# Issue pacing and completion semaphores of the embedding-row gathers, with the Vector and Scalar waits that consume them

A Trainium2 kernel in raw Bass, reviewed for correctness before it was run.

## The reference

~~~python
import numpy as np
import jax
import jax.numpy as jnp
def _softmax(x, axis=-1):
    return jax.nn.softmax(x, axis=axis)
def _gelu(x):
    return jax.nn.gelu(x, approximate=True)
def _silu(x):
    return jax.nn.silu(x)
def _sigmoid(x):
    return jax.nn.sigmoid(x)
def _layernorm(x, axis=-1, eps=1e-05):
    m = jnp.mean(x, axis=axis, keepdims=True)
    v = jnp.var(x, axis=axis, keepdims=True)
    return (x - m) / jnp.sqrt(v + eps)
def _scatter_add(tgt, idx, src, axis=0):
    return tgt.at[idx].add(src)
def _segment_sum(src, seg, n):
    return jax.ops.segment_sum(src, seg, n)
kernel_name = 'mk_rec_standalone_d1_rec_r8_114307'
def setup_inputs(seed: int=0):
    np.random.seed(seed)
    _w = jnp.asarray
    def _rec_inputs():
        import jax
        import jax.numpy as jnp
        _rk = jax.random.key(seed)
        r_ds_input = -0.00338568 + 1.0005 * jax.random.normal(jax.random.fold_in(_rk, 1), (2048, 13), jnp.float32)
        r_sp_input = jnp.stack([jax.random.randint(jax.random.fold_in(jax.random.fold_in(_rk, 2), 0), (2048,), 2, 12500, jnp.int32), jax.random.randint(jax.random.fold_in(jax.random.fold_in(_rk, 2), 1), (2048,), 1, 99999, jnp.int32), jax.random.randint(jax.random.fold_in(jax.random.fold_in(_rk, 2), 2), (2048,), 0, 12500, jnp.int32), jax.random.randint(jax.random.fold_in(jax.random.fold_in(_rk, 2), 3), (2048,), 5, 12500, jnp.int32), jax.random.randint(jax.random.fold_in(jax.random.fold_in(_rk, 2), 4), (2048,), 20, 99993, jnp.int32), jax.random.randint(jax.random.fold_in(jax.random.fold_in(_rk, 2), 5), (2048,), 0, 99993, jnp.int32), jax.random.randint(jax.random.fold_in(jax.random.fold_in(_rk, 2), 6), (2048,), 2, 99999, jnp.int32), jax.random.randint(jax.random.fold_in(jax.random.fold_in(_rk, 2), 7), (2048,), 2, 99995, jnp.int32), jax.random.randint(jax.random.fold_in(jax.random.fold_in(_rk, 2), 8), (2048,), 0, 99999, jnp.int32), jax.random.randint(jax.random.fold_in(jax.random.fold_in(_rk, 2), 9), (2048,), 2, 99986, jnp.int32), jax.random.randint(jax.random.fold_in(jax.random.fold_in(_rk, 2), 10), (2048,), 4, 99999, jnp.int32), jax.random.randint(jax.random.fold_in(jax.random.fold_in(_rk, 2), 11), (2048,), 15, 99999, jnp.int32), jax.random.randint(jax.random.fold_in(jax.random.fold_in(_rk, 2), 12), (2048,), 0, 99989, jnp.int32), jax.random.randint(jax.random.fold_in(jax.random.fold_in(_rk, 2), 13), (2048,), 5, 99990, jnp.int32), jax.random.randint(jax.random.fold_in(jax.random.fold_in(_rk, 2), 14), (2048,), 2, 99996, jnp.int32), jax.random.randint(jax.random.fold_in(jax.random.fold_in(_rk, 2), 15), (2048,), 3, 99994, jnp.int32), jax.random.randint(jax.random.fold_in(jax.random.fold_in(_rk, 2), 16), (2048,), 0, 99998, jnp.int32), jax.random.randint(jax.random.fold_in(jax.random.fold_in(_rk, 2), 17), (2048,), 13, 99998, jnp.int32), jax.random.randint(jax.random.fold_in(jax.random.fold_in(_rk, 2), 18), (2048,), 10, 12498, jnp.int32), jax.random.randint(jax.random.fold_in(jax.random.fold_in(_rk, 2), 19), (2048,), 0, 99999, jnp.int32), jax.random.randint(jax.random.fold_in(jax.random.fold_in(_rk, 2), 20), (2048,), 0, 99995, jnp.int32), jax.random.randint(jax.random.fold_in(jax.random.fold_in(_rk, 2), 21), (2048,), 1, 99998, jnp.int32), jax.random.randint(jax.random.fold_in(jax.random.fold_in(_rk, 2), 22), (2048,), 1, 99997, jnp.int32), jax.random.randint(jax.random.fold_in(jax.random.fold_in(_rk, 2), 23), (2048,), 2, 99989, jnp.int32), jax.random.randint(jax.random.fold_in(jax.random.fold_in(_rk, 2), 24), (2048,), 6, 12500, jnp.int32), jax.random.randint(jax.random.fold_in(jax.random.fold_in(_rk, 2), 25), (2048,), 2, 99995, jnp.int32)], axis=1)
        return (r_ds_input, r_sp_input)
    r_ds_input, r_sp_input = _rec_inputs()
    def _L0_rec_setup():
        import jax, jax.numpy as jnp
        import numpy as np
        B = 2048
        DS_DIM = 13
        SP_DIM = 26
        NUM_CATS = 12500
        EMBED_DIM = 32
        HID = [256, 128]
        key = jax.random.key(seed)
        ks = jax.random.split(key, 12)
        ds_input = jax.random.normal(ks[0], (B, DS_DIM), dtype=jnp.float32)
        sp_input = jax.random.randint(ks[1], (B, SP_DIM), 0, NUM_CATS, dtype=jnp.int64)
        xav = float(np.sqrt(2.0 / (NUM_CATS + EMBED_DIM)))
        emb_tables = jax.random.normal(ks[2], (SP_DIM, NUM_CATS, EMBED_DIM), dtype=jnp.float32) * xav
        lin_tables = jax.random.normal(ks[3], (SP_DIM, NUM_CATS, 1), dtype=jnp.float32) * 0.02
        lin_w = jax.random.normal(ks[4], (1, DS_DIM), dtype=jnp.float32) * 0.1
        lin_b = jnp.zeros((1,), dtype=jnp.float32)
        d0 = EMBED_DIM + DS_DIM
        w1 = jax.random.normal(ks[5], (HID[0], d0), dtype=jnp.float32) * float(np.sqrt(1.0 / d0))
        b1 = jnp.zeros((HID[0],), dtype=jnp.float32)
        w2 = jax.random.normal(ks[6], (HID[1], HID[0]), dtype=jnp.float32) * float(np.sqrt(1.0 / HID[0]))
        b2 = jnp.zeros((HID[1],), dtype=jnp.float32)
        fw = jax.random.normal(ks[7], (1, HID[1]), dtype=jnp.float32) * float(np.sqrt(1.0 / HID[1]))
        fb = jnp.zeros((1,), dtype=jnp.float32)
        return {'ds_input': ds_input, 'sp_input': sp_input, 'emb_tables': emb_tables, 'lin_tables': lin_tables, 'lin_w': lin_w, 'lin_b': lin_b, 'w1': w1, 'b1': b1, 'w2': w2, 'b2': b2, 'fw': fw, 'fb': fb}
    _L0_rec_all = _L0_rec_setup()
    _L0_rec_in = {k: v for k, v in _L0_rec_all.items() if k in ('emb_tables', 'lin_tables', 'lin_w', 'lin_b', 'w1', 'b1', 'w2', 'b2', 'fw', 'fb')}
    del _L0_rec_all
    return {'r_ds_input': r_ds_input, 'r_sp_input': r_sp_input, 'L0_rec_emb_tables': _L0_rec_in['emb_tables'], 'L0_rec_lin_tables': _L0_rec_in['lin_tables'], 'L0_rec_lin_w': _L0_rec_in['lin_w'], 'L0_rec_lin_b': _L0_rec_in['lin_b'], 'L0_rec_w1': _L0_rec_in['w1'], 'L0_rec_b1': _L0_rec_in['b1'], 'L0_rec_w2': _L0_rec_in['w2'], 'L0_rec_b2': _L0_rec_in['b2'], 'L0_rec_fw': _L0_rec_in['fw'], 'L0_rec_fb': _L0_rec_in['fb']}
def reference(r_ds_input, r_sp_input, L0_rec_emb_tables, L0_rec_lin_tables, L0_rec_lin_w, L0_rec_lin_b, L0_rec_w1, L0_rec_b1, L0_rec_w2, L0_rec_b2, L0_rec_fw, L0_rec_fb):
    import jax
    import jax.numpy as jnp
    def _L0_rec_ref(ds_input, sp_input, emb_tables, lin_tables, lin_w, lin_b, w1, b1, w2, b2, fw, fb):
        import jax, jax.numpy as jnp
        import numpy as np
        B = 2048
        DS_DIM = 13
        SP_DIM = 26
        NUM_CATS = 12500
        EMBED_DIM = 32
        HID = [256, 128]
        F = emb_tables.shape[0]
        fidx = jnp.arange(F)[None, :]
        sp_emb = emb_tables[fidx, sp_input]
        lin_vals = lin_tables[fidx, sp_input, 0]
        lin_output = ds_input @ lin_w.T + lin_b + jnp.sum(lin_vals, axis=1, keepdims=True)
        s = jnp.sum(sp_emb, axis=1)
        bi_pooled = 0.5 * (s * s - jnp.sum(sp_emb * sp_emb, axis=1))
        x = jnp.concatenate([bi_pooled, ds_input], axis=1)
        h = jax.nn.relu(x @ w1.T + b1)
        h = jax.nn.relu(h @ w2.T + b2)
        out = jax.nn.sigmoid(h @ fw.T + fb + lin_output)
        return out
    y = _L0_rec_ref(r_ds_input, r_sp_input, L0_rec_emb_tables, L0_rec_lin_tables, L0_rec_lin_w, L0_rec_lin_b, L0_rec_w1, L0_rec_b1, L0_rec_w2, L0_rec_b2, L0_rec_fw, L0_rec_fb)
    return y
_drawn_inputs = setup_inputs
def setup_inputs(seed=0):
    import zlib
    import numpy as np
    out = dict(_drawn_inputs(seed))
    spreads = {'L0_rec_b1': (0.0, 0.356), 'L0_rec_b2': (0.0, 0.1)}
    factors = {'L0_rec_emb_tables': 8.0}
    for name, (base, spread) in spreads.items():
        noise = np.random.default_rng([zlib.crc32(name.encode()), seed]).standard_normal(out[name].shape)
        drawn = base * np.exp(spread * noise) if base else spread * noise
        out[name] = jnp.asarray(drawn.astype(out[name].dtype))
    for name, factor in factors.items():
        out[name] = (out[name] * factor).astype(out[name].dtype)
    return out
~~~

## The kernel before

This version passed the check below.

Parts that the change does not touch are left out, as marked.

~~~python
import itertools
import concourse.bass as bass
from concourse import mybir
from contextlib import ExitStack
def build_deep_fm(nc, cats, dense_rows, dense_cols, first, sparse, cols, table, tabs, w1x, w2t, b2c, fwc, linw, out):
    fp32 = mybir.dt.float32
    bf16 = mybir.dt.bfloat16
    fp16 = mybir.dt.float16
    f32r = mybir.dt.float32r
    i32 = mybir.dt.int32
    ALU = mybir.AluOpType
    ACT = mybir.ActivationFunctionType
    AX = mybir.AxisListType
    P = 128
    X, B = w1x.shape[0], dense_rows.shape[1]
    TILES = B // P
    F = sparse.shape[1] // TILES
    ROWS = table.shape[0] // F
    CATS = cats
    APART_BY = (ROWS - CATS) // 127
    W = table.shape[1]
    E = W - 1
    H1 = w1x.shape[1]
    H2 = w2t.shape[1]
    HC = H1 // P
    MMF = tabs.shape[0]
    J, CHUNKS = 14, 7
    CS = J * W
    TW = CHUNKS * CS
    assert tabs.shape[2] == TW
    TB = 4
    N = TB * P
    BLOCKS = TILES // TB
    SUMMED = MMF - 1
    A0, B0 = 2 * TB, TILES - 2
    PEF = [MMF if A0 <= t < A0 + TB or t >= B0 else SUMMED for t in range(TILES)]
    GF = [F - PEF[t] for t in range(TILES)]
    GMAX = max(GF)
    SQ, SUM, BOTH = slice(0, E), slice(E, 2 * E), slice(E, E + W)
    LIN = slice(2 * E, 2 * E + 1)
    X_PAIRS, X_LIN, X_DENSE = slice(0, E), slice(E, W), slice(W, X)
    X_SQ, X_END, X_LAST_LIN = slice(2 * E, 3 * E), slice(0, 3 * E), slice(3 * E, 3 * E + 1)
    X_GAP = slice(E, 2 * E)
    V = E + W
    D = linw.shape[1]
    RING = 4
    SLOTS = 3 * CHUNKS
    R = MMF * TILES
    FIRST_ACT = 2
    SINGLE = 5
    def casts_until(f, k):
        return CHUNKS * f + (k + 1 if f < MMF - 1 else min(k, SINGLE) + 1)
    MUL, SHIFT = 293, 12
    assert all(h * MUL >> SHIFT == h // J for h in range(J * CHUNKS))
    JOBS = [(f, b * TB) for f in range(SUMMED) for b in range(BLOCKS)] + [(SUMMED, A0), (SUMMED, B0)]
    NJ = len(JOBS)
    SIZE = [TB] * (NJ - 1) + [2]
    PAIR = [sum(SIZE[:j]) // 2 for j in range(NJ)]
    PAIRS = sum(SIZE) // 2
    CANDS = 3
    DVE_GATES = [3, 2, 2, 2, 2] + [3] * (NJ - 9) + [2] * 4
    ACT_GATES = [CHUNKS - n for n in DVE_GATES]
    DVE_UNTIL = [sum(DVE_GATES[:j]) for j in range(NJ + 1)]
    ACT_UNTIL = [sum(ACT_GATES[:j]) for j in range(NJ + 1)]
    FIRST_OF = [min(j for j, (g, t) in enumerate(JOBS) if g == f) for f in range(MMF)]
    SUMMED_OF = [JOBS.index((SUMMED - 1, b * TB)) for b in range(BLOCKS)]
    APART = [t for t in range(TILES) if PEF[t] > SUMMED]
    CHUNK_AT = {(FIRST_OF[f - 1] + c // 2, c % 2): [(f, c)] for f in range(1, MMF - 1) for c in range(CHUNKS)}
    CHUNK_AT[0, 1][:0] = CHUNK_AT.pop((0, 0))
    LAST_AT = {(FIRST_OF[MMF - 2] + c // 4, c % 4): c for c in range(SINGLE)}
    LAST_CAST = FIRST_OF[MMF - 2] + 2
    TILE_AT = {2 * t + 2: t for t in range(TILES - 5)}
    TILE_AT[NJ - 7] = TILES - 5
    TILE_IN = {NJ - 4: TILES - 4, NJ - 3: TILES - 3}
    LAST = TILES - 1
    SPLIT = GF[LAST] - 5
    END_PARTS = [range(SPLIT, GF[LAST] - 2), range(GF[LAST] - 2, GF[LAST] - 1), range(GF[LAST] - 1, GF[LAST])]
    def gathered_until(t):
        return 16 * sum(GF[u] for u in range(t % RING, t + 1, RING))
    def codes_until(j):
        return 16 * (j // 3 + (j % 3 == 2))
    TURN, L1A, L1B, L2, L3 = range(5)
    AT = {(0, 6): TURN, (1, 6): L1A, (2, 2): L1B, (3, 0): L2, (3, 5): L3}
    GROUPS = [range(0, TB), range(TB, 2 * TB), range(B0 - 2, B0), range(A0, A0 + TB), range(B0, B0 + 1), range(B0 + 1, TILES)]
    PAIR_G, A_G, E_G, F_G = range(2, 6)
    HIDDEN = {SUMMED_OF[0] + 2: 0, SUMMED_OF[1] + 2: 1}
    AT_A = {(2, 3): TURN, (2, 6): L1A, (3, 1): L1B, (3, 4): L2}
    HALVES = (0, 4)
    AHEAD = 400
    LET_OF = [[30, 30, 30, 440, 40, 40, 40, 340]] + [[135, 101] * TB] * (NJ - 5) + [[175] * 8, [175] * 8, [150] * 8, [280] * 4]
    LET = [0] + list(itertools.accumulate(itertools.chain.from_iterable(LET_OF)))
    assert len(LET) == 1 + sum(SIZE) * len(HALVES)
    assert AHEAD + LET[-1] > 100 * sum(GF)
    def begun_until(n):
        return min(h for h in range(len(LET)) if AHEAD + LET[h] > 100 * n)
    COLS = [slice(g[0] % TB * P, g[-1] % TB * P + P) for g in GROUPS]
    SAMPLES = [slice(g[0] * P, g[-1] * P + P) for g in GROUPS]
    codes_dram = nc.dram_tensor("codes_dram", (R, P), fp16).ap()
    ctx = ExitStack()
    with ctx:
        def sb(name, shape, dt=fp32):
            return ctx.enter_context(nc.sbuf_tensor(name, shape, dt))
        def pb(name, shape, dt=fp32):
            return ctx.enter_context(nc.psum_tensor(name, shape, dt))
        def sem(name):
            return ctx.enter_context(nc.semaphore(name))
# ... lines 107 to 117 left out
        row_idx = sb("row_idx", [P, TILES * F], i32)
        rows = [sb(f"rows{k}", [P, GMAX * W]) for k in range(RING)]
        squares = sb("squares", [P, GMAX * E])
        sums = sb("sums", [P, 2, V])
        end_rows = sb("end_rows", [P, GF[LAST] - SPLIT, V])
        col_raw = sb("col_raw", [R, P], i32)
        col_wrap = sb("col_wrap", [R, P], i32)
        col_hi = sb("col_hi", [R, P], i32)
        col_code = sb("col_code", [R, P], fp16)
        codes = [sb(f"codes{k}", [P, N], fp16) for k in range(3)]
        distance = sb("distance", [P, max(ACT_GATES), N], bf16)
        gates = sb("gates", [P, SLOTS, N], f32r)
        key_i = sb("key_i", [P, 2, CHUNKS], i32)
# ... lines 131 to 168 left out
        TOTAL = [bank_b, bank_b, bank_b, bank_a, bank_b, bank_b]
# ... lines 170 to 172 left out
        YP = [bank_b, bank_b, bank_b, end[1][:, 1, :], bank_a, bank_a]
# ... lines 174 to 194 left out
        high_shown = sem("high_shown")
        low_made = sem("low_made")
        key_spread = sem("key_spread")
        key_copied = sem("key_copied")
        distance_made = sem("distance_made")
        dve_gates = sem("dve_gates")
        act_gates = sem("act_gates")
        half_tile_begun = sem("half_tile_begun")
        half_matched = sem("half_matched")
        first_matched = sem("first_matched")
        dense_summed = sem("dense_summed")
        lin_added = sem("lin_added")
        gates_used = sem("gates_used")
        picked = sem("picked")
        pick_summed = sem("pick_summed")
        picks_squared = sem("picks_squared")
        picks_reduced = sem("picks_reduced")
        last_squared = sem("last_squared")
        gathered = [sem(f"gathered{k}") for k in range(RING)]
        gathered_end = [sem(f"gathered_end{k}") for k in range(3)]
        end_squared = sem("end_squared")
        squared = sem("squared")
        reduced = sem("reduced")
        folded = sem("folded")
        sums_squared = sem("sums_squared")
        lin_copied = sem("lin_copied")
        x_made = sem("x_made")
        h1_done = sem("h1_done")
        h1_made = [sem(f"h1_made{c}") for c in range(HC)]
        h2_done = sem("h2_done")
        h2_made = sem("h2_made")
        y_done = sem("y_done")
        y_summed = sem("y_summed")
        y_made = sem("y_made")
        stored = [sem(f"stored{k}") for k in range(2)]
        block = ctx.enter_context(nc.Block(no_gpsimd_drain=True))
        @block.sync
        def _(sp):
# ... lines 233 to 264 left out
            for m in range(len(GROUPS)):
                sp.wait_ge(y_made, m + 1)
                sp.dma_start(out[SAMPLES[m], :].rearrange("n o -> o n"),
                             y_last if m == F_G else y[:, m % 2, COLS[m]]).then_inc(stored[m % 2], 16)
            sp.wait_ge(stored[0], 16 * 3)
            sp.wait_ge(stored[1], 16 * 3)
        @block.gpsimd
        def _(pool):
            pool.iota(field_base[:, :], pattern=[[ROWS, F]], base=0, channel_multiplier=0).then_inc(made_ids, 1)
            pool.iota(last_row_i[:, :], pattern=[[1, 1]], base=CATS - 1, channel_multiplier=APART_BY).then_inc(made_ids, 1)
            pool.iota(key_i[:, 0, :], pattern=[[P, CHUNKS]], base=0, channel_multiplier=1).then_inc(made_ids, 1)
            pool.iota(key_i[:, 1, :], pattern=[[-P, CHUNKS]], base=0, channel_multiplier=-1).then_inc(made_ids, 1)
            pool.iota(sub_i[:, :], pattern=[[1, J]], base=0, channel_multiplier=0).then_inc(made_ids, 1)
            pool.memset(ident[:, :], 0.0).then_inc(made_ident, 1)
            pool.wait_ge(made_ident, 1)
            pool.affine_select(out=ident[:, :], in_=ident[:, :], compare_op=ALU.not_equal, fill=1.0,
                               base=0, pattern=[[-1, P]], channel_multiplier=1).then_inc(made_ident, 1)
            for t in range(TILES):
                if t < 2:
                    pool.wait_ge(idx_set, t + 1)
                if t >= RING:
                    pool.wait_ge(reduced, 2 * (t - RING + 1))
                pool.nop(nofuse=True)
                for g in range(GF[t]):
                    n = sum(GF[:t]) + g
                    if begun_until(n) > 0:
                        pool.wait_ge(half_tile_begun, begun_until(n))
                        pool.nop(nofuse=True)
                    at = t * F + F - GF[t] + g
                    to, landed = rows[t % RING][:, g * W:(g + 1) * W], gathered[t % RING]
                    if t == LAST and g >= SPLIT:
                        to, landed = end_rows[:, g - SPLIT, BOTH], gathered_end[max(0, g - END_PARTS[0][-1])]
                    pool.indirect_dma_start(
                        out=to, out_offset=None, in_=table[:, :],
                        in_offset=bass.IndirectOffsetOnAxis(ap=row_idx[:, at:at + 1], axis=0),
                    ).then_inc(landed, 16)
        @block.vector
        def _(dve):
            def first_rows():
                nc.vector.tensor_scalar(first_wrap[:, :], first_raw[:, :], 0, CATS, ALU.is_lt, ALU.mult).then_inc(key_step, 1)
                dve.wait_ge(key_step, 2)
                nc.vector.scalar_tensor_tensor(first_wrap[:, :], first_raw[:, :], last_row[:, 0:1], first_wrap[:, :], ALU.min,
                                               ALU.add).then_inc(key_step, 1)
                dve.wait_ge(key_step, 3)
                nc.vector.scalar_tensor_tensor(row_idx[:, 0:F], first_wrap[:, 0:F], 0, field_base[:, :], ALU.max,
                                               ALU.add).then_inc(idx_set, 1)
                nc.vector.tensor_scalar(key_cat[:, :], first_wrap[:, F:], 0, CATS - 1, ALU.max, ALU.min).then_inc(key_step, 1)
                dve.wait_ge(key_step, 4)
                nc.vector.tensor_scalar(key_hi[:, :], key_cat[:, :], 7, None, ALU.arith_shift_right).then_inc(key_step, 1)
# ... lines 314 to 321 left out
            def other_rows():
# ... lines 323 to 327 left out
                nc.vector.scalar_tensor_tensor(
                    row_idx[:, F:].rearrange("p (t f) -> p t f", f=F), idx_wrap[:, F:].rearrange("p (t f) -> p t f", f=F),
                    0, field_base[:, :].unsqueeze(1).broadcast_to([P, TILES - 1, F]), ALU.max, ALU.add).then_inc(idx_set, 1)
            def find_codes(part):
                if part == 0:
# ... lines 333 to 337 left out
                    dve.wait_ge(col_step, 2)
                    nc.vector.tensor_scalar(col_raw[:, :], col_wrap[:, :], 0, None, ALU.max).then_inc(col_step, 1)
                    dve.wait_ge(col_step, 3)
                    nc.vector.tensor_scalar(col_hi[:, :], col_raw[:, :], 7, None, ALU.arith_shift_right).then_inc(col_step, 1)
                else:
                    nc.vector.tensor_scalar(col_wrap[:, :], col_raw[:, :], P - 1, None, ALU.bitwise_and).then_inc(col_step, 1)
                    dve.wait_ge(col_step, 5)
# ... lines 345 to 350 left out
            def find_subs():
                nc.vector.tensor_scalar(sub_hi[:, :].rearrange("p (t f) -> p t f", f=MMF),
                                        idx_wrap[:, :].rearrange("p (t f) -> p t f", f=F)[:, :, 0:MMF], 0, CATS - 1,
                                        ALU.max, ALU.min).then_inc(sub_step, 1)
                dve.wait_ge(sub_step, 1)
                nc.vector.tensor_scalar(sub_hi[:, :], sub_hi[:, :], 7, None, ALU.arith_shift_right).then_inc(sub_step, 1)
# ... lines 357 to 371 left out
            def make_gates(j, k0, k1):
                if j < 2:
                    dve.wait_ge(key_spread, 2 * j + 1)
                else:
                    dve.wait_ge(key_copied, j - 1)
                for k in range(k0, k1):
# ... lines 378 to 392 left out
            def pick(j, h):
                f, t = JOBS[j][0], JOBS[j][1] + 2 * h
                p = PAIR[j] + h
                if h == 0:
                    dve.wait_ge(half_matched, j + 1)
                else:
                    dve.wait_ge(gates_used, (j + 1) * CHUNKS)
                if p >= 2:
# ... lines 401 to 406 left out
                dve.wait_ge(picked, p + 1)
                to = picks[:, t:t + 2, f, :]
                if f == SUMMED:
                    to = last_picks[:, APART.index(t):APART.index(t) + 2, BOTH]
                nc.vector.tensor_reduce(to, masked[p % 2][:, :, :].rearrange("p t (s w) -> p t w s", w=W),
                                        AX.X, ALU.add).then_inc(pick_summed, 1)
            def pick_last(i):
                p, t = PAIRS - 1, B0 + i
                if i == 0:
                    dve.wait_ge(first_matched, 1)
                else:
                    dve.wait_ge(gates_used, NJ * CHUNKS)
                dve.wait_ge(pick_summed, p - 1)
# ... lines 420 to 433 left out
            def sum_picks(b, i0, i1, parts):
                c = slice(b * TB + i0, b * TB + i1)
                dve.wait_ge(pick_summed, 2 * (SUMMED_OF[b] + 1))
                dve.wait_ge(reduced, 2 * min(b * TB + TB, B0))
                nc.vector.tensor_reduce(pick_sums[:, c, BOTH], picks[:, c, 0:parts, :].rearrange("p t f w -> p t w f"),
                                        AX.X, ALU.add).then_inc(picks_reduced, 1)
            def add_dense(b, n):
                c = slice(b * TB, (b + 1) * TB)
                dve.wait_ge(dense_summed, 2)
                dve.wait_ge(picks_reduced, n)
                nc.vector.tensor_tensor(pick_sums[:, c, V - 1], pick_sums[:, c, V - 1], dense_lin[:, c],
                                        ALU.add).then_inc(lin_added, 1)
            def sum_pick_squares(b, i0, i1, parts, n):
                c = slice(b * TB + i0, b * TB + i1)
                dve.wait_ge(picks_squared, n)
                nc.vector.tensor_reduce(pick_sums[:, c, SQ], pick_sq[:, c, 0:parts, :].rearrange("p t f e -> p t e f"),
                                        AX.X, ALU.add).then_inc(picks_reduced, 1)
            def sum_rows(t, n, f0, f1, to, to_sq):
                nc.vector.tensor_reduce(to, rows[t % RING][:, f0 * W:f1 * W]
                                        .rearrange("p (f w) -> p w f", w=W), AX.X, ALU.add).then_inc(reduced, 1)
                dve.wait_ge(squared, n + 1)
                nc.vector.tensor_reduce(to_sq, squares[:, f0 * E:f1 * E]
                                        .rearrange("p (f e) -> p e f", e=E), AX.X, ALU.add).then_inc(reduced, 1)
            def sum_tile(t):
                dve.wait_ge(gathered[t % RING], gathered_until(t))
                sum_rows(t, t, 0, GF[t], picks[:, t, SUMMED, :], pick_sq[:, t, SUMMED, :])
            def make_x(m):
                w = COLS[m]
                dve.wait_ge(sums_squared, m + 1)
                nc.vector.tensor_tensor(xT[X_PAIRS, SAMPLES[m]], sum_sq[SUM, w], TOTAL[m][SQ, w], ALU.subtract).then_inc(x_made, 1)
            def copy_sums(m):
                dve.wait_ge(folded, m + 1)
                nc.vector.tensor_copy(x_and_y[X_SQ, SAMPLES[m]], TOTAL[m][SQ, COLS[m]]).then_inc(x_made, 1)
                nc.vector.tensor_copy(x_and_y[X_LAST_LIN, SAMPLES[m]], TOTAL[m][LIN, COLS[m]]).then_inc(lin_copied, 1)
            def relu1(m, c):
                w = COLS[m]
                dve.wait_ge(h1_done, m * HC + c + 1)
                nc.vector.tensor_scalar(h1[:, c, w], (H1A, H1B)[c][m][:, w], 0.0, None, ALU.max).then_inc(h1_made[c], 1)
            def add_lin(m):
                w = COLS[m]
                dve.wait_ge(y_done, m + 1)
                dve.wait_ge(lin_copied, m + 1)
                if m >= 2:
# ... lines 477 to 545 left out
                if (j, 3) in LAST_AT:
                    low_chunk(MMF - 1, LAST_AT[j, 3])
                if j == LAST_CAST:
                    low_piece(MMF - 1, SINGLE, CHUNKS)
                if j in TILE_AT:
                    sum_tile(TILE_AT[j])
                if j == 5:
                    dve.wait_ge(weights_in, 16 * 7)
                    nc.vector.tensor_scalar(w1_sb[X_SQ, :], w1_sb[X_PAIRS, :], -0.5, None, ALU.mult).then_inc(w1_scaled, 1)
                    nc.vector.tensor_scalar(w1_sb[X_PAIRS, :], w1_sb[X_PAIRS, :], 0.5, None, ALU.mult).then_inc(w1_scaled, 1)
                    sum_dense()
            sum_picks(BLOCKS - 1, 0, 2, MMF)
            sum_picks(BLOCKS - 1, 2, TB, SUMMED)
            add_dense(BLOCKS - 1, 2 * BLOCKS)
            sum_pick_squares(BLOCKS - 1, 0, 2, MMF, BLOCKS)
            sum_pick_squares(BLOCKS - 1, 2, TB, SUMMED, BLOCKS + 1)
            make_x(PAIR_G)
            pick(NJ - 2, 0)
            dve.wait_ge(gathered[B0 % RING], gathered_until(B0))
            sum_rows(B0, B0, 0, GF[B0], sums[:, 0, BOTH], sums[:, 0, SQ])
            pick(NJ - 2, 1)
            add_lin(PAIR_G)
            make_x(A_G)
            pick_last(0)
            make_x(E_G)
            dve.wait_ge(gathered[LAST % RING], gathered_until(LAST) - 16 * (GF[LAST] - SPLIT))
            sum_rows(LAST, LAST, 0, SPLIT, sums[:, 1, BOTH], sums[:, 1, SQ])
            pick_last(1)
            add_lin(A_G)
            copy_sums(F_G)
            add_lin(E_G)
            relu1(F_G, 1)
        @block.scalar
        def _(act):
            def high_piece(f, c0, c1):
                nc.scalar.copy(high[f % 2][:, c0:c1, :].rearrange("p c m -> p (c m)"),
                               stage[:, c0 * CS:c1 * CS]).then_inc(high_made, 1)
            def high_chunk(f, c):
                if c == 0:
                    act.wait_ge(stage_in, 16 * f)
                    if f >= 2:
                        act.wait_ge(gates_used, FIRST_OF[f - 1] * CHUNKS)
                high_piece(f, c, c + 1)
                act.wait_ge(high_made, casts_until(f, c))
                act.wait_ge(low_made, casts_until(f, c) - 1)
                nc.scalar.copy(bank_b[:, 0:CS], high[f % 2][:, c, :]).then_inc(high_shown, 1)
            def copy_keys(j):
                act.wait_ge(codes_in[j % 3], codes_until(j))
                act.wait_ge(dve_gates, DVE_UNTIL[j])
                nc.scalar.copy(bank_a[:, 0:SIZE[j] * P], codes[j % 3][:, 0:SIZE[j] * P]).then_inc(key_copied, 1)
            def measure(j, k):
                c = DVE_GATES[j] + k
                keys = bank_b if j < 2 else codes[j % 3]
                nc.scalar.activation(distance[:, k, 0:SIZE[j] * P], keys[:, 0:SIZE[j] * P], ACT.Square,
                                     bias=minus_key[:, c:c + 1]).then_inc(distance_made, 1)
            def clip(j, k):
                g = j * CHUNKS + DVE_GATES[j] + k
                act.wait_ge(distance_made, ACT_UNTIL[j] + k + 1)
                if g >= SLOTS:
                    act.wait_ge(gates_used, g - SLOTS + 1)
                nc.scalar.activation(gates[:, g % SLOTS, 0:SIZE[j] * P], distance[:, k, 0:SIZE[j] * P], ACT.Relu, bias=one[:, 0:1],
                                     scale=-1.0).then_inc(act_gates, 1)
            def make_gates(j, k0, k1):
                act.wait_ge(act_gates, ACT_UNTIL[j - 1] + min(k1, ACT_GATES[j - 1]))
                for k in range(k0, k1):
                    measure(j, k)
                for k in range(k0, k1):
                    clip(j, k)
            def square_picks(b, i0, i1):
                c = slice(b * TB + i0, b * TB + i1)
                act.wait_ge(pick_summed, 2 * (SUMMED_OF[b] + 1))
                nc.scalar.activation(pick_sq[:, c, 0:SUMMED, :], picks[:, c, 0:SUMMED, 0:E],
                                     ACT.Square).then_inc(picks_squared, 1)
            def square_last(i0, i1):
                act.wait_ge(pick_summed, PAIRS - 3 + i1 // 2 if i1 <= TB else PAIRS - 1 + i1 - TB)
                nc.scalar.activation(last_picks[:, i0:i1, SQ], last_picks[:, i0:i1, SUM],
                                     ACT.Square).then_inc(last_squared, 1)
            def square_rows(t, at, f0, f1):
                if at >= 1:
                    act.wait_ge(reduced, 2 * at)
                nc.scalar.activation(
                    squares[:, f0 * E:f1 * E].rearrange("p (f e) -> p f e", e=E),
                    rows[t % RING][:, f0 * W:f1 * W].rearrange("p (f w) -> p f w", w=W)[:, :, 0:E],
                    ACT.Square).then_inc(squared, 1)
            def square_tile(t):
                act.wait_ge(gathered[t % RING], gathered_until(t))
                square_rows(t, t, 0, GF[t])
            def square_sums(m):
                w = COLS[m]
                act.wait_ge(folded, m + 1)
                if m >= 1:
                    act.wait_ge(x_made, m)
                nc.scalar.activation(sum_sq[SUM, w], TOTAL[m][SUM, w], ACT.Square).then_inc(sums_squared, 1)
                if m < F_G:
                    nc.scalar.copy(xT[X_LIN, SAMPLES[m]], TOTAL[m][LIN, w]).then_inc(lin_copied, 1)
            def relu1(m, c):
                w = COLS[m]
                act.wait_ge(h1_done, m * HC + c + 1)
                nc.scalar.activation(h1[:, c, w], (H1A, H1B)[c][m][:, w], ACT.Relu).then_inc(h1_made[c], 1)
            def relu2(m):
                w = COLS[m]
                act.wait_ge(h2_done, m + 1)
                nc.scalar.activation(h2[:, w], H2P[m][:, w], ACT.Relu, bias=b2_sb[:, 0:1]).then_inc(h2_made, 1)
            def sigmoid(m):
                w = COLS[m]
                act.wait_ge(y_summed, m + 1)
                nc.scalar.activation(y[:, m % 2, w], y[:, m % 2, w], ACT.Sigmoid).then_inc(y_made, 1)
            def square_end(part):
                f = slice(END_PARTS[part][0] - SPLIT, END_PARTS[part][-1] + 1 - SPLIT)
                act.wait_ge(gathered_end[part], 16 * len(END_PARTS[part]))
                nc.scalar.activation(end_rows[:, f, SQ], end_rows[:, f, SUM], ACT.Square).then_inc(end_squared, 1)
            def square_last_sums(m):
                act.wait_ge(folded, m + 1)
                nc.scalar.activation(x_and_y[X_PAIRS, SAMPLES[m]], TOTAL[m][SUM, COLS[m]], ACT.Square).then_inc(sums_squared, 1)
            def last_sigmoid(m):
                w = COLS[m]
                act.wait_ge(y_done, m + 1)
                nc.scalar.activation(y_last, YP[m][0:1, w], ACT.Sigmoid).then_inc(y_made, 1)
            def high_first(c):
                act.wait_ge(first_in[c], 16)
                high_piece(0, c, c + 1)
            high_first(0)
            act.wait_ge(consts_made, 4)
            act.wait_ge(key_spread, 2)
            measure(0, 0)
            high_first(1)
            high_first(2)
            for k in range(ACT_GATES[0]):
# ... lines 674 to 676 left out
                clip(0, k)
            act.wait_ge(key_spread, 4)
            make_gates(1, 0, ACT_GATES[1])
            act.wait_ge(weights_in, 16 * 7)
            for j in range(NJ - 2):
                if j in HIDDEN:
# ... lines 683 to 693 left out
                if j in HIDDEN:
                    relu1(HIDDEN[j], 1)
                else:
                    make_gates(j + 2, FIRST_ACT, ACT_GATES[j + 2])
                for at in range(1, 4):
# ... lines 699 to 709 left out
                    make_gates(j + 2, FIRST_ACT, ACT_GATES[j + 2])
                    relu2(HIDDEN[j])
                    sigmoid(HIDDEN[j])
            square_picks(BLOCKS - 1, 0, 2)
            square_picks(BLOCKS - 1, 2, TB)
            square_sums(PAIR_G)
            square_tile(B0)
            relu1(PAIR_G, 0)
            relu1(PAIR_G, 1)
            square_last(0, 2)
            relu2(PAIR_G)
            square_last(2, TB)
            square_sums(A_G)
            sigmoid(PAIR_G)
            relu1(A_G, 0)
            square_last(TB, TB + 1)
            relu1(A_G, 1)
            square_sums(E_G)
            act.wait_ge(gathered[LAST % RING], gathered_until(LAST) - 16 * (GF[LAST] - SPLIT))
            square_rows(LAST, LAST, 0, SPLIT)
            relu2(A_G)
            relu1(E_G, 0)
            relu1(E_G, 1)
            square_end(0)
            square_end(1)
            square_last(TB + 1, TB + 2)
            square_end(2)
            relu2(E_G)
            square_last_sums(F_G)
            relu1(F_G, 0)
            sigmoid(A_G)
            sigmoid(E_G)
            relu2(F_G)
            last_sigmoid(F_G)
        @block.tensor
        def _(pe):
            def chunk(j, i, k):
                f = JOBS[j][0]
                g = j * CHUNKS + k
                if i == 0:
                    if k < DVE_GATES[j]:
                        pe.wait_ge(dve_gates, DVE_UNTIL[j] + k + 1)
                    else:
                        pe.wait_ge(act_gates, ACT_UNTIL[j] + (k - DVE_GATES[j]) + 1)
                    if j == FIRST_OF[f] and (f < MMF - 1 or k <= SINGLE):
                        pe.wait_ge(low_made, casts_until(f, k))
                to = cand[(PAIR[j] + i // 2) % CANDS][:, i % 2, 0:CS]
                gate = gates[:, g % SLOTS, i * P:(i + 1) * P]
                first = nc.tensor.matmul(to, gate, high[f % 2][:, k, :], start=(k == 0), stop=False)
                if k in HALVES:
                    first.then_inc(half_tile_begun, 1)
                last = nc.tensor.matmul(to, gate, low[f % 2][:, k, :], start=False, stop=(k == CHUNKS - 1))
                if i == SIZE[j] - 1:
                    last.then_inc(gates_used, 1)
                elif i == 1 and k == CHUNKS - 1:
                    last.then_inc(half_matched, 1)
                elif j == NJ - 1 and k == CHUNKS - 1:
                    last.then_inc(first_matched, 1)
            def turn(m, t, parts=()):
                last = turn_picks(m, t, not parts and t not in APART)
                if t in APART:
                    last = turn_last_picks(m, t, not parts)
                for at in parts:
                    last = turn_rows(m, t, at, at == parts[-1])
                return last
            def turn_picks(m, t, end_of=False):
                c = slice(t % TB * P, (t % TB + 1) * P)
                return nc.tensor.matmul(TOTAL[m][0:V, c], pick_sums[:, t, :], ident[:, :], start=True, stop=end_of)
            def turn_last_picks(m, t, end_of):
                c = slice(t % TB * P, (t % TB + 1) * P)
                i = APART.index(t)
                pe.wait_ge(last_squared, i // 2 + 1 if i < TB else i - TB + 3)
                return nc.tensor.matmul(TOTAL[m][0:V, c], last_picks[:, i, :], ident[:, :], start=False, stop=end_of)
            def turn_rows(m, t, at, end_of):
                c = slice(t % TB * P, (t % TB + 1) * P)
                pe.wait_ge(reduced, 2 * (B0 + at) + 2)
                return nc.tensor.matmul(TOTAL[m][0:V, c], sums[:, at, :], ident[:, :], start=False, stop=end_of)
            def layer1(m, k):
                w = COLS[m]
# ... lines 789 to 793 left out
                elif H1A[m] is H1B[m]:
                    pe.wait_ge(h1_made[0], m + 1)
                x = X_END if m == F_G else slice(0, X)
                nc.tensor.matmul((H1A, H1B)[k][m][:, w], w1_sb[x, k * P:(k + 1) * P], x_and_y[x, SAMPLES[m]], start=True,
                                 stop=True).then_inc(h1_done, 1)
            def layer2(m):
                w = COLS[m]
# ... lines 801 to 806 left out
            def layer3(m):
                w = COLS[m]
                pe.wait_ge(h2_made, m + 1)
                nc.tensor.matmul(YP[m][0:1, w], fw_sb[:, :], h2[:, w], start=(m < F_G), stop=True).then_inc(y_done, 1)
            def linear(m):
                pe.wait_ge(y_summed, m)
                pe.wait_ge(lin_copied, m + 1)
                nc.tensor.matmul(YP[m][0:1, COLS[m]], one[X_LAST_LIN, :], x_and_y[X_LAST_LIN, SAMPLES[m]], start=True, stop=False,
                                 tile_position=(3 * E, 0))
            def turn_group(m, reductions, dense):
# ... lines 817 to 822 left out
            spare = cand[(PAIRS - 1) % CANDS][:, 0, :]
            def idle_products(count):
                for n in range(count):
                    nc.tensor.matmul(spare, idle[:, 0:P], idle[:, :], start=True, stop=True)
            pe.wait_ge(made_idle, 1)
            idle_products(7)
            def spread_keys(j, bank):
                for t in range(TB):
                    last = nc.tensor.matmul(bank[:, t * P:(t + 1) * P],
                                            key_code[:, j * TB + t:j * TB + t + 1].broadcast_to([P, P]), ident16[:, :],
                                            start=True, stop=True)
                last.then_inc(key_spread, 1)
            pe.wait_ge(consts_made, 4)
# ... lines 836 to 847 left out
            for j in range(1, NJ - 1):
                for i in range(TB):
                    p = PAIR[j] + i // 2
                    if i % 2 == 0 and p >= CANDS:
                        pe.wait_ge(picked, p - CANDS + 1)
                    for k in range(CHUNKS):
                        chunk(j, i, k)
                        if j in HIDDEN and (i, k) in AT:
                            m, step = HIDDEN[j], AT[i, k]
                            if step == TURN:
# ... lines 858 to 862 left out
                            elif step == L3:
                                layer3(m)
                            else:
                                layer1(m, step - L1A)
                        elif j == NJ - 2 and (i, k) in AT_A:
                            step = AT_A[i, k]
                            if step == TURN:
                                turn_group(PAIR_G, 2 * BLOCKS + 1, BLOCKS)
                            elif step == L2:
                                layer2(PAIR_G)
                            else:
                                layer1(PAIR_G, step - L1A)
            j = NJ - 1
# ... lines 876 to 895 left out
            pe.wait_ge(picks_reduced, 2 * BLOCKS + 2)
            turn(E_G, B0, (0,)).then_inc(folded, 1)
            chunk(j, 1, 2)
            layer2(A_G)
# ... lines 900 to 903 left out
            layer1(E_G, 1)
            turn_picks(F_G, LAST)
            turn_rows(F_G, LAST, 1, False)
            layer2(E_G)
            turn_last_picks(F_G, LAST, False)
# ... lines 909 to 922 left out
def kernel(r_ds_input, r_sp_input, L0_rec_emb_tables, L0_rec_lin_tables, L0_rec_lin_w, L0_rec_lin_b,
# ... lines 924 to 930 left out
    B = sp.shape[0]
    F, C, E = emb.shape
    H1, H2 = w1.shape[0], w2.shape[0]
    P, M = 128, 8
    J, CHUNKS = 14, 7
# ... lines 936 to 958 left out
    aps = [nc.dram_tensor(n, a.shape, mybir.dt.from_np(a.dtype), kind="ExternalInput").ap()
           for n, a in arrays.items()]
    out = nc.dram_tensor("out", (ds.shape[0], 1), mybir.dt.float32, kind="ExternalOutput").ap()
# ... lines 962 to 964 left out
~~~

## The change

The change keeps only a few indirect gathers in flight on the Pool queue. Gather n is issued once gather n - 2 has landed, and each ring slot's completion semaphore is split by the parity of the gather's global number, so a semaphore has at most one transfer outstanding. The Vector and Scalar engines then wait on both parities before they read a slot. The last five rows keep their own `gathered_end` semaphores and are issued without waiting for one another.

~~~diff
--- before.py
+++ after.py
@@ -74,10 +74,15 @@
     TILE_IN = {NJ - 4: TILES - 4, NJ - 3: TILES - 3}
     LAST = TILES - 1
     SPLIT = GF[LAST] - 5
     END_PARTS = [range(SPLIT, GF[LAST] - 2), range(GF[LAST] - 2, GF[LAST] - 1), range(GF[LAST] - 1, GF[LAST])]
-    def gathered_until(t):
-        return 16 * sum(GF[u] for u in range(t % RING, t + 1, RING))
+    def gathered_until(t, q):
+        return 16 * sum((sum(GF[:u]) + g) % 2 == q for u in range(t % RING, t + 1, RING)
+                        for g in range(SPLIT if u == LAST else GF[u]))
+    def landed_by(n):
+        t = max(u for u in range(TILES) if sum(GF[:u]) <= n)
+        return t % RING, 16 * sum((sum(GF[:u]) + g) % 2 == n % 2 for u in range(t % RING, t + 1, RING)
+                                  for g in range(GF[u]) if sum(GF[:u]) + g <= n)
     def codes_until(j):
         return 16 * (j // 3 + (j % 3 == 2))
     TURN, L1A, L1B, L2, L3 = range(5)
     AT = {(0, 6): TURN, (1, 6): L1A, (2, 2): L1B, (3, 0): L2, (3, 5): L3}
@@ -209,9 +214,9 @@
         pick_summed = sem("pick_summed")
         picks_squared = sem("picks_squared")
         picks_reduced = sem("picks_reduced")
         last_squared = sem("last_squared")
-        gathered = [sem(f"gathered{k}") for k in range(RING)]
+        gathered = [[sem(f"gathered{k}_{q}") for q in range(2)] for k in range(RING)]
         gathered_end = [sem(f"gathered_end{k}") for k in range(3)]
         end_squared = sem("end_squared")
         squared = sem("squared")
         reduced = sem("reduced")
@@ -289,10 +294,14 @@
                     n = sum(GF[:t]) + g
                     if begun_until(n) > 0:
                         pool.wait_ge(half_tile_begun, begun_until(n))
                         pool.nop(nofuse=True)
+                    if n >= 2 and not (t == LAST and g >= SPLIT + 2):
+                        slot, count = landed_by(n - 2)
+                        pool.wait_ge(gathered[slot][n % 2], count)
+                        pool.nop(nofuse=True)
                     at = t * F + F - GF[t] + g
-                    to, landed = rows[t % RING][:, g * W:(g + 1) * W], gathered[t % RING]
+                    to, landed = rows[t % RING][:, g * W:(g + 1) * W], gathered[t % RING][n % 2]
                     if t == LAST and g >= SPLIT:
                         to, landed = end_rows[:, g - SPLIT, BOTH], gathered_end[max(0, g - END_PARTS[0][-1])]
                     pool.indirect_dma_start(
                         out=to, out_offset=None, in_=table[:, :],
@@ -454,9 +463,10 @@
                 dve.wait_ge(squared, n + 1)
                 nc.vector.tensor_reduce(to_sq, squares[:, f0 * E:f1 * E]
                                         .rearrange("p (f e) -> p e f", e=E), AX.X, ALU.add).then_inc(reduced, 1)
             def sum_tile(t):
-                dve.wait_ge(gathered[t % RING], gathered_until(t))
+                for q in range(2):
+                    dve.wait_ge(gathered[t % RING][q], gathered_until(t, q))
                 sum_rows(t, t, 0, GF[t], picks[:, t, SUMMED, :], pick_sq[:, t, SUMMED, :])
             def make_x(m):
                 w = COLS[m]
                 dve.wait_ge(sums_squared, m + 1)
@@ -560,16 +570,18 @@
             sum_pick_squares(BLOCKS - 1, 0, 2, MMF, BLOCKS)
             sum_pick_squares(BLOCKS - 1, 2, TB, SUMMED, BLOCKS + 1)
             make_x(PAIR_G)
             pick(NJ - 2, 0)
-            dve.wait_ge(gathered[B0 % RING], gathered_until(B0))
+            for q in range(2):
+                dve.wait_ge(gathered[B0 % RING][q], gathered_until(B0, q))
             sum_rows(B0, B0, 0, GF[B0], sums[:, 0, BOTH], sums[:, 0, SQ])
             pick(NJ - 2, 1)
             add_lin(PAIR_G)
             make_x(A_G)
             pick_last(0)
             make_x(E_G)
-            dve.wait_ge(gathered[LAST % RING], gathered_until(LAST) - 16 * (GF[LAST] - SPLIT))
+            for q in range(2):
+                dve.wait_ge(gathered[LAST % RING][q], gathered_until(LAST, q))
             sum_rows(LAST, LAST, 0, SPLIT, sums[:, 1, BOTH], sums[:, 1, SQ])
             pick_last(1)
             add_lin(A_G)
             copy_sums(F_G)
@@ -627,9 +639,10 @@
                     squares[:, f0 * E:f1 * E].rearrange("p (f e) -> p f e", e=E),
                     rows[t % RING][:, f0 * W:f1 * W].rearrange("p (f w) -> p f w", w=W)[:, :, 0:E],
                     ACT.Square).then_inc(squared, 1)
             def square_tile(t):
-                act.wait_ge(gathered[t % RING], gathered_until(t))
+                for q in range(2):
+                    act.wait_ge(gathered[t % RING][q], gathered_until(t, q))
                 square_rows(t, t, 0, GF[t])
             def square_sums(m):
                 w = COLS[m]
                 act.wait_ge(folded, m + 1)
@@ -724,9 +737,10 @@
             relu1(A_G, 0)
             square_last(TB, TB + 1)
             relu1(A_G, 1)
             square_sums(E_G)
-            act.wait_ge(gathered[LAST % RING], gathered_until(LAST) - 16 * (GF[LAST] - SPLIT))
+            for q in range(2):
+                act.wait_ge(gathered[LAST % RING][q], gathered_until(LAST, q))
             square_rows(LAST, LAST, 0, SPLIT)
             relu2(A_G)
             relu1(E_G, 0)
             relu1(E_G, 1)
~~~

## The check

The check is the build for the chip, then a run in the instruction-level simulator with its race detector on. The run must end, and the outputs must be finite and agree with the reference within bounds. The ways it can end:

A. it passes
B. a data race: two accesses to the same memory (SBUF, PSUM or DRAM) that nothing orders, a PSUM bank conflict among them
C. a semaphore race: a wait that different increments can meet, or an increment or clear that is not ordered with a wait and can change what the wait sees
D. deadlock or hang: instructions wait on each other for ever, whether the build finds the cycle, the simulator stops, or the run times out
E. NaN or inf turns up in an output or on the way
F. wrong values: finite, but they differ from the reference by more than the check allows
G. a read of memory that was never written or still holds another tile's data, or an access out of bounds
H. the build refuses the kernel: no space, an operand or instruction that the hardware rules do not allow, or a check of the builder such as low-precision accumulation
I. the chip stops the program with an error

## The review, before the run

`M = 8` in the wrapper and `R = MMF * TILES` rows on partitions point to MMF = 8. Then `GF` is 19 for ten tiles and 18 for tiles 8–11, 14 and 15, 298 gathers in all. LAST = 15 starts at n = 280 and SPLIT = 13.

**Pool's new wait.** `landed_by(n - 2)` finds the tile of n - 2 and counts the gathers of that slot and parity up to n - 2. The increment goes to `gathered[t % RING][n % 2]`, with the same n and the same parity rule. When Pool waits, it has issued only gathers up to n - 1, and n - 1 has the other parity. The count therefore equals everything issued so far on that semaphore, and no other set of increments can meet it.

The Trainium skill ("DMA: Bandwidth & Descriptors") warns that an intermediate count is ambiguous when two transfers in flight share a semaphore. Here one transfer per semaphore is outstanding, so intermediate counts are sound.

**Tile boundaries.** For g = 0 and 1, n - 2 lies in the previous tile, and the function returns that tile's slot. Tiles of 19 flip the starting parity, and both functions compute it from `sum(GF[:u]) + g`, so they stay in step.

**The tail.** This is the place that deserves the least trust.
- At g = 13 (n = 293) the wait is for n = 291. Parity 1 of slot 3 has 10 + 10 + 9 + 6 = 35 gathers, count 560.
- At g = 14 (n = 294) the wait is for n = 292. Parity 0 has 9 + 9 + 9 + 7 = 34 gathers, count 544.
- At g = 15 the wait would name gather 13, which increments `gathered_end[0]`. The condition `g >= SPLIT + 2` skips it, so no wait can hang there.

**Consumers.** `gathered_until(15, q)` uses `range(SPLIT if u == LAST else GF[u])` and gives 544 and 560. Their sum, 1104, is the old threshold of 16 × 69. For other tiles the parities together cover every g, so waiting on both gives the same ordering as the old single wait. `sum_tile`, `square_tile`, the explicit B0 wait and both LAST waits were all converted.

**Slot reuse.** `pool.wait_ge(reduced, 2 * (t - RING + 1))` still precedes tile t's gathers. The second `reduced` increment of tile t - 4 follows `dve.wait_ge(squared, n + 1)`, so Scalar's wait and read and Vector's waits and reads are finished. Later increments on the same semaphores are therefore ordered after the consumers' waits.

**Deadlock.** The new wait depends only on a transfer Pool has already issued. That transfer needs no further Pool instruction or other engine. The `half_tile_begun`, `idx_set` and `reduced` waits are unchanged, so the change adds no backward edge between engines. Gathers may arrive later, which only costs time.

**Safe after checking:**
- `gathered_end[0]` still collects three transfers, and `square_end(0)` waits for all 48.
- Four more semaphores are allocated, with distinct names. Counts are smaller than before.
- Each new Pool wait is followed by `pool.nop(nofuse=True)`, as in the existing pattern. Vector and Scalar already issue consecutive waits, for example in `add_lin` and `high_chunk`.
- `LAST` and `SPLIT` are defined before the new functions, and `landed_by` never receives a negative n.
- Addresses, row indices, shapes, dtypes, PSUM banks and arithmetic are untouched.
- Unshown code could still call the one-argument `gathered_until`, but every visible use was converted and the rest goes through `sum_tile` and `square_tile`.

Chances: A 0.94, B 0.01, C 0.02, D 0.01, E 0.002, F 0.005, G 0.003, H 0.008, I 0.002.

Forecast: A

## The result

The version passed the check. It also gave the right result on a Trainium2 chip.

## An earlier try

An earlier version of this change failed with a semaphore race:

~~~text
SemaphoreRace: Pool (I-201) waits for semaphore $147 gathered0 >= 16, which can be met by Pool (I-196) (incremented it to 16) and also by Pool (I-199) (incremented it to 32): on hardware the wait may pass after either.
~~~

From that version to this one:

~~~diff
--- before.py
+++ after.py
@@ -69,39 +69,41 @@
     CHUNK_AT[0, 1][:0] = CHUNK_AT.pop((0, 0))
     LAST_AT = {(FIRST_OF[MMF - 2] + c // 4, c % 4): c for c in range(SINGLE)}
     LAST_CAST = FIRST_OF[MMF - 2] + 2
     TILE_AT = {2 * t + 2: t for t in range(TILES - 5)}
     TILE_AT[NJ - 7] = TILES - 5
     TILE_IN = {NJ - 4: TILES - 4, NJ - 3: TILES - 3}
     LAST = TILES - 1
     SPLIT = GF[LAST] - 5
     END_PARTS = [range(SPLIT, GF[LAST] - 2), range(GF[LAST] - 2, GF[LAST] - 1), range(GF[LAST] - 1, GF[LAST])]
-    def gathered_until(t):
-        return 16 * sum(GF[u] for u in range(t % RING, t + 1, RING))
+    def gathered_until(t, q):
+        return 16 * sum((sum(GF[:u]) + g) % 2 == q for u in range(t % RING, t + 1, RING)
+                        for g in range(SPLIT if u == LAST else GF[u]))
+    def landed_by(n):
+        t = max(u for u in range(TILES) if sum(GF[:u]) <= n)
+        return t % RING, 16 * sum((sum(GF[:u]) + g) % 2 == n % 2 for u in range(t % RING, t + 1, RING)
+                                  for g in range(GF[u]) if sum(GF[:u]) + g <= n)
     def codes_until(j):
         return 16 * (j // 3 + (j % 3 == 2))
     TURN, L1A, L1B, L2, L3 = range(5)
     AT = {(0, 6): TURN, (1, 6): L1A, (2, 2): L1B, (3, 0): L2, (3, 5): L3}
     GROUPS = [range(0, TB), range(TB, 2 * TB), range(B0 - 2, B0), range(A0, A0 + TB), range(B0, B0 + 1), range(B0 + 1, TILES)]
     PAIR_G, A_G, E_G, F_G = range(2, 6)
     HIDDEN = {SUMMED_OF[0] + 2: 0, SUMMED_OF[1] + 2: 1}
     AT_A = {(2, 3): TURN, (2, 6): L1A, (3, 1): L1B, (3, 4): L2}
     HALVES = (0, 4)
     AHEAD = 400
     LET_OF = [[30, 30, 30, 440, 40, 40, 40, 340]] + [[135, 101] * TB] * (NJ - 5) + [[175] * 8, [175] * 8, [150] * 8, [280] * 4]
     LET = [0] + list(itertools.accumulate(itertools.chain.from_iterable(LET_OF)))
     assert len(LET) == 1 + sum(SIZE) * len(HALVES)
     assert AHEAD + LET[-1] > 100 * sum(GF)
     def begun_until(n):
         return min(h for h in range(len(LET)) if AHEAD + LET[h] > 100 * n)
-    def landed_at(n):
-        t = max(u for u in range(TILES) if sum(GF[:u]) <= n)
-        return t % RING, 16 * (n + 1 - sum(GF[u] for u in range(t) if u % RING != t % RING))
     COLS = [slice(g[0] % TB * P, g[-1] % TB * P + P) for g in GROUPS]
     SAMPLES = [slice(g[0] * P, g[-1] * P + P) for g in GROUPS]
     codes_dram = nc.dram_tensor("codes_dram", (R, P), fp16).ap()
     ctx = ExitStack()
     with ctx:
         def sb(name, shape, dt=fp32):
             return ctx.enter_context(nc.sbuf_tensor(name, shape, dt))
         def pb(name, shape, dt=fp32):
             return ctx.enter_context(nc.psum_tensor(name, shape, dt))
@@ -207,19 +209,19 @@
         first_matched = sem("first_matched")
         dense_summed = sem("dense_summed")
         lin_added = sem("lin_added")
         gates_used = sem("gates_used")
         picked = sem("picked")
         pick_summed = sem("pick_summed")
         picks_squared = sem("picks_squared")
         picks_reduced = sem("picks_reduced")
         last_squared = sem("last_squared")
-        gathered = [sem(f"gathered{k}") for k in range(RING)]
+        gathered = [[sem(f"gathered{k}_{q}") for q in range(2)] for k in range(RING)]
         gathered_end = [sem(f"gathered_end{k}") for k in range(3)]
         end_squared = sem("end_squared")
         squared = sem("squared")
         reduced = sem("reduced")
         folded = sem("folded")
         sums_squared = sem("sums_squared")
         lin_copied = sem("lin_copied")
         x_made = sem("x_made")
         h1_done = sem("h1_done")
@@ -288,23 +290,23 @@
                 if t >= RING:
                     pool.wait_ge(reduced, 2 * (t - RING + 1))
                 pool.nop(nofuse=True)
                 for g in range(GF[t]):
                     n = sum(GF[:t]) + g
                     if begun_until(n) > 0:
                         pool.wait_ge(half_tile_begun, begun_until(n))
                         pool.nop(nofuse=True)
                     if n >= 2 and not (t == LAST and g >= SPLIT + 2):
-                        slot, count = landed_at(n - 2)
-                        pool.wait_ge(gathered[slot], count)
+                        slot, count = landed_by(n - 2)
+                        pool.wait_ge(gathered[slot][n % 2], count)
                         pool.nop(nofuse=True)
                     at = t * F + F - GF[t] + g
-                    to, landed = rows[t % RING][:, g * W:(g + 1) * W], gathered[t % RING]
+                    to, landed = rows[t % RING][:, g * W:(g + 1) * W], gathered[t % RING][n % 2]
                     if t == LAST and g >= SPLIT:
                         to, landed = end_rows[:, g - SPLIT, BOTH], gathered_end[max(0, g - END_PARTS[0][-1])]
                     pool.indirect_dma_start(
                         out=to, out_offset=None, in_=table[:, :],
                         in_offset=bass.IndirectOffsetOnAxis(ap=row_idx[:, at:at + 1], axis=0),
                     ).then_inc(landed, 16)
         @block.vector
         def _(dve):
             def first_rows():
@@ -456,19 +458,20 @@
                 nc.vector.tensor_reduce(pick_sums[:, c, SQ], pick_sq[:, c, 0:parts, :].rearrange("p t f e -> p t e f"),
                                         AX.X, ALU.add).then_inc(picks_reduced, 1)
             def sum_rows(t, n, f0, f1, to, to_sq):
                 nc.vector.tensor_reduce(to, rows[t % RING][:, f0 * W:f1 * W]
                                         .rearrange("p (f w) -> p w f", w=W), AX.X, ALU.add).then_inc(reduced, 1)
                 dve.wait_ge(squared, n + 1)
                 nc.vector.tensor_reduce(to_sq, squares[:, f0 * E:f1 * E]
                                         .rearrange("p (f e) -> p e f", e=E), AX.X, ALU.add).then_inc(reduced, 1)
             def sum_tile(t):
-                dve.wait_ge(gathered[t % RING], gathered_until(t))
+                for q in range(2):
+                    dve.wait_ge(gathered[t % RING][q], gathered_until(t, q))
                 sum_rows(t, t, 0, GF[t], picks[:, t, SUMMED, :], pick_sq[:, t, SUMMED, :])
             def make_x(m):
                 w = COLS[m]
                 dve.wait_ge(sums_squared, m + 1)
                 nc.vector.tensor_tensor(xT[X_PAIRS, SAMPLES[m]], sum_sq[SUM, w], TOTAL[m][SQ, w], ALU.subtract).then_inc(x_made, 1)
             def copy_sums(m):
                 dve.wait_ge(folded, m + 1)
                 nc.vector.tensor_copy(x_and_y[X_SQ, SAMPLES[m]], TOTAL[m][SQ, COLS[m]]).then_inc(x_made, 1)
                 nc.vector.tensor_copy(x_and_y[X_LAST_LIN, SAMPLES[m]], TOTAL[m][LIN, COLS[m]]).then_inc(lin_copied, 1)
@@ -562,26 +565,28 @@
                     nc.vector.tensor_scalar(w1_sb[X_PAIRS, :], w1_sb[X_PAIRS, :], 0.5, None, ALU.mult).then_inc(w1_scaled, 1)
                     sum_dense()
             sum_picks(BLOCKS - 1, 0, 2, MMF)
             sum_picks(BLOCKS - 1, 2, TB, SUMMED)
             add_dense(BLOCKS - 1, 2 * BLOCKS)
             sum_pick_squares(BLOCKS - 1, 0, 2, MMF, BLOCKS)
             sum_pick_squares(BLOCKS - 1, 2, TB, SUMMED, BLOCKS + 1)
             make_x(PAIR_G)
             pick(NJ - 2, 0)
-            dve.wait_ge(gathered[B0 % RING], gathered_until(B0))
+            for q in range(2):
+                dve.wait_ge(gathered[B0 % RING][q], gathered_until(B0, q))
             sum_rows(B0, B0, 0, GF[B0], sums[:, 0, BOTH], sums[:, 0, SQ])
             pick(NJ - 2, 1)
             add_lin(PAIR_G)
             make_x(A_G)
             pick_last(0)
             make_x(E_G)
-            dve.wait_ge(gathered[LAST % RING], gathered_until(LAST) - 16 * (GF[LAST] - SPLIT))
+            for q in range(2):
+                dve.wait_ge(gathered[LAST % RING][q], gathered_until(LAST, q))
             sum_rows(LAST, LAST, 0, SPLIT, sums[:, 1, BOTH], sums[:, 1, SQ])
             pick_last(1)
             add_lin(A_G)
             copy_sums(F_G)
             add_lin(E_G)
             relu1(F_G, 1)
         @block.scalar
         def _(act):
             def high_piece(f, c0, c1):
@@ -629,19 +634,20 @@
                                      ACT.Square).then_inc(last_squared, 1)
             def square_rows(t, at, f0, f1):
                 if at >= 1:
                     act.wait_ge(reduced, 2 * at)
                 nc.scalar.activation(
                     squares[:, f0 * E:f1 * E].rearrange("p (f e) -> p f e", e=E),
                     rows[t % RING][:, f0 * W:f1 * W].rearrange("p (f w) -> p f w", w=W)[:, :, 0:E],
                     ACT.Square).then_inc(squared, 1)
             def square_tile(t):
-                act.wait_ge(gathered[t % RING], gathered_until(t))
+                for q in range(2):
+                    act.wait_ge(gathered[t % RING][q], gathered_until(t, q))
                 square_rows(t, t, 0, GF[t])
             def square_sums(m):
                 w = COLS[m]
                 act.wait_ge(folded, m + 1)
                 if m >= 1:
                     act.wait_ge(x_made, m)
                 nc.scalar.activation(sum_sq[SUM, w], TOTAL[m][SUM, w], ACT.Square).then_inc(sums_squared, 1)
                 if m < F_G:
                     nc.scalar.copy(xT[X_LIN, SAMPLES[m]], TOTAL[m][LIN, w]).then_inc(lin_copied, 1)
@@ -726,19 +732,20 @@
             square_last(0, 2)
             relu2(PAIR_G)
             square_last(2, TB)
             square_sums(A_G)
             sigmoid(PAIR_G)
             relu1(A_G, 0)
             square_last(TB, TB + 1)
             relu1(A_G, 1)
             square_sums(E_G)
-            act.wait_ge(gathered[LAST % RING], gathered_until(LAST) - 16 * (GF[LAST] - SPLIT))
+            for q in range(2):
+                act.wait_ge(gathered[LAST % RING][q], gathered_until(LAST, q))
             square_rows(LAST, LAST, 0, SPLIT)
             relu2(A_G)
             relu1(E_G, 0)
             relu1(E_G, 1)
             square_end(0)
             square_end(1)
             square_last(TB + 1, TB + 2)
             square_end(2)
             relu2(E_G)
~~~

## Why

The earlier try, which differs from this version in the semaphores and their counts, decides the main point. It paced Pool the same way, gather n after gather n - 2, but used one `gathered` semaphore per ring slot. `landed_at(0)` gives slot 0 and 16 * (0 + 1) = 16, and no other gather number gives 16 on that slot, so the reported wait is the one before gather 2. Gathers 0 and 1 were both in flight on `gathered0`. The tool names both: one "(incremented it to 16)" and one "(incremented it to 32)". Order of issue does not say which of the two filled the count.

**The pacing wait.** Now the increment goes to `gathered[t % RING][n % 2]` and the wait to `gathered[slot][n % 2]`. Before gather n, Pool has issued nothing beyond n - 1, and n - 1 has the other parity. Before gather 2, `gathered[0][0]` carries gather 0 only. The next increment on a parity can be issued only after the previous one has been waited for, so each threshold has one increment that can meet it.

**Parity over tiles.** Tiles have 19 or 18 gathers, so the starting parity changes. Both counting functions use `sum(GF[:u]) + g`. A count by `g % 2` would break in tile 1, which starts at n = 19. Nine of its gathers are even and ten are odd, but parity 0 would be expected ten times. `sum_tile(1)` would wait for 160 where 144 arrive. The next tile in that slot, tile 5, stands behind `pool.wait_ge(reduced, 2 * (t - RING + 1))`, which needs `sum_tile(1)`, so the kernel would hang (not run).

**The tail.** From g = 13 of tile 15 the gathers increment `gathered_end`. The waits at g = 13 and 14 name n = 291 and 292, counts 560 and 544, both on slot 3. Without `not (t == LAST and g >= SPLIT + 2)`, g = 15 would wait for n = 293, and `landed_by` would ask 16 * 36 = 576 of a semaphore that ends at 560. Nothing later in the code raises it, so Pool would stop there (not run).

**Consumers.** `gathered_until` stops at `SPLIT` for the last tile and gives 544 and 560. Together they equal the old 16 * 69 = 1104. Waiting for one parity only could leave the last gather of the other parity unordered with the reads (not run).

**Shared semaphores that remain.** `gathered_end[0]` takes three transfers that may overlap. `square_end(0)` waits for 48, their whole sum, so the order of arrival does not matter. The version before the change was sound for the same reason: it waited only for totals, and `reduced` held back the next tile in the slot.

**Slot reuse.** The second `reduced` increment of a tile follows `dve.wait_ge(squared, n + 1)`, so both readers are done before Pool refills the slot.

The evidence does not show whether the pacing makes the kernel faster, nor what the Pool waits cost. No run leaves out the tail exception or one parity wait.

## On a chip

The chip run gave the right result; rarer timings and the speed remain open. The Trainium skill ("DMA: Bandwidth & Descriptors") says a transfer's 16 increments arrive from separate engines and can mix with those of another transfer on the same semaphore, so a single right run would not by itself have cleared the earlier form. That this version is free of it rests on the code, which keeps one transfer outstanding per parity semaphore and waits for the full sum on `gathered_end[0]`.

## The review in hindsight

The forecast was right. The deciding step was "The count therefore equals everything issued so far on that semaphore, and no other set of increments can meet it." It was reached by listing what Pool has issued when it waits and noting that n - 1 has the other parity. The same listing applied to the earlier try finds two transfers outstanding on `gathered0` against a threshold of 16, which is what the tool reported.

The tail was chosen as the least trusted place and worked out in numbers. The review saw that the exception prevents a hang at g = 15. It did not give the count that would have been asked, 576 against a final 560, but the conclusion stands. The run shows no real flaw in the argument.

## What to carry to other kernels

When a wait is added for one transfer out of a stream, list every transfer that can have been issued on that semaphore before the wait passes. A threshold below their full sum may be met by the wrong one. Two forms to check for are one transfer in flight per semaphore, as with alternating parity semaphores here, and a wait for the total with later transfers on that semaphore held back until it has passed. When a count is split, check that producer, pacing wait and consumers all number the transfers by the same rule, and recount where some transfers go to another semaphore.
